# A change to a kernel

A Trainium2 kernel in raw Bass. Each change is traced through the code before it is run; then its result is given, and at the end why.

## The inputs

The reference program's inputs, by name, type and shape:

~~~text
x: float32 [6250, 96]
src: int32 [200000]
dst: int32 [200000]
edge_attr_96: float32 [200000, 96]
L0_gnn_W: float32 [96, 96]
L0_gnn_att_src: float32 [96]
L0_gnn_att_dst: float32 [96]
L0_gnn_bias: float32 [96]
L1_gnn_W_pre: float32 [96, 96]
L1_gnn_b_pre: float32 [96]
L1_gnn_W1: float32 [96, 96]
L1_gnn_b1: float32 [96]
L1_gnn_W2: float32 [96, 96]
L1_gnn_b2: float32 [96]
~~~

## The kernel

This version passes the check below. Parts that the changes do not touch are left out, as marked.

~~~python
from contextlib import ExitStack
import concourse.bass as bass
from concourse import mybir
FP32 = mybir.dt.float32
INT32 = mybir.dt.int32
INT16 = mybir.dt.int16
BF16 = mybir.dt.bfloat16
ALU = mybir.AluOpType
ACT = mybir.ActivationFunctionType
AX = mybir.AxisListType
P = 128
TILES = 8
SLOTS = 5
RING = 3
WIN = 72
SLIM = 40
# ... lines 17 to 19 left out
SLOPE = 0.2
EPS = 1e-5
CB = 4
BOOKED = 5
# ... lines 24 to 29 stand in the diff
    GE = P * TILES
    GROUPS = -(-E // GE)
    ROUNDS = (GROUPS - 1) // SLOTS
    LAST = GROUPS - 1
    LAST_E = E - LAST * GE
    LAST_T = next(t for t in range(1, TILES + 1) if LAST_E % t == 0 and LAST_E // t <= P)
    assert LAST == ROUNDS * SLOTS and LAST_T == TILES // 2
    D1 = D + 1
    D2 = D + 2
# ... lines 39 to 41 left out
    assert LAST_N <= P and CHUNKS % RING == 1
    FULL = N // P
    NP = CHUNKS * CN
    assert NP >= N + WIN
    SLIM_G = SLIM_ROUNDS * SLOTS
    TG = GROUPS - SLIM_G
    TAB_G = (SLIM_G, TG)
    EVEN = TG // 16 * 16
    assert SLIM_G <= TG <= P and 1 < SLIM_ROUNDS < ROUNDS and EVEN < TG - 1
    MB = 3
    MN = MB * P
    MCHUNKS = -(-(FULL + 1 - CB) // MB)
    REST_B = FULL + 1 - MCHUNKS * MB
    assert REST_B == CB == 4
# ... lines 56 to 58 left out
    assert 0 < LAST_P < N - FULL * P
    STORED = 16 * (MCHUNKS + 5)
    DUE = 16
    assert MCHUNKS < DUE
    MAXW = -(-(N - 1) // SLIM)
    BITS = N.bit_length()
    ctx = ExitStack()
    with ctx:
        def sb(name, shape, dt=FP32):
            return ctx.enter_context(nc.sbuf_tensor(name, shape, dt))
        def sem(name):
            return ctx.enter_context(nc.semaphore(name))
        def sems(name, n):
# ... lines 72 to 77 stand in the diff
        acc = sb("acc", [D1, NP])
        x1 = sb("x1", [P, NP // P, D2])
        src_i = sb("src_i", [P, 2, SLOTS, TILES], INT32)
        src_last = sb("src_last", [P, LAST_T], INT32)
        dst_i = sb("dst_i", [P, 2, SLOTS, TILES], INT32)
        rows = sb("rows", [P, SLOTS, TILES * D2])
        attr = sb("attr", [P, SLOTS, TILES * D])
# ... lines 85 to 96 left out
        onehot_x = sb("onehot_x", [P, TILES * WIN])
        no_node = sb("no_node", [P, TILES], INT32)
# ... lines 99 to 119 left out
        rows_next = hot[:, :, :, :].rearrange("p s i e -> p (s i e)").bitcast(FP32)[:, 0:SLOTS * TILES * D2]\
# ... lines 121 to 133 left out
        dsts = attr[0:TG, :, :].rearrange("p s n -> p (s n)")[:, 0:2 * GE].bitcast(INT32)\
            .rearrange("p (k e) -> p k e", k=2)
        score = attr[:, :, :].rearrange("p s n -> p (s n)")[:, 0:SLOTS * TILES * WIN].rearrange("p (u n) -> p u n", u=SLOTS)
        further_other = attr[:, SLOTS - 1, 0:TILES * WIN]
        assert SLOTS * TILES * WIN <= (SLOTS - 1) * TILES * D
        low = sb("low", [TG, 2])
        high = sb("high", [TG, 2])
        steps_i = sb("steps_i", [TG, 2, MAXW], INT32)
        more = sb("more", [TG, 2, MAXW])
        extra = sb("extra", [TG, 2])
        line = sb("line", [1, 2, GROUPS])
        upto = sb("upto", [1, GROUPS])
        run = sb("run", [1, GROUPS])
        win_tab = sb("win_tab", [1, 3, GROUPS + 1], INT32)
        group_no = sb("group_no", [TG, 2], INT32)
        chunk_end = sb("chunk_end", [TG, MCHUNKS], INT32)
# ... lines 150 to 152 left out
        ready = onehot[0:1, :, :].rearrange("p s n -> p (s n)")[:, 0:ROUNDS * MCHUNKS]\
            .rearrange("p (r c) -> p r c", c=MCHUNKS)
        ready_n = sb("ready_n", [1, ROUNDS + 2])
        due_tab = sb("due_tab", [1, ROUNDS + 1], INT32)
# ... lines 157 to 160 left out
        assert max(b - a for a, b in zip(PIECE, PIECE[1:])) <= PART and ERA % HOTS == 0 and HC >= BOOKED * P
        key_i = sb("key_i", [P, NB], INT32)
# ... lines 163 to 167 left out
        assert at_got + BOOKED * D <= 2 * NP
        h32 = node[:, 0:at_tab].rearrange("p (a d) -> p a d", d=D)
        tab = node[:, at_tab:at_src].bitcast(BF16).rearrange("p (a k d) -> p a k d", k=3, d=D)
        src_all = node[:, at_src:at_src16].bitcast(INT32)
        src16 = node[:, at_src16:at_got].bitcast(INT16).rearrange("p (r e) -> p r e", r=3)
        got = node[:, at_got:at_got + BOOKED * D].rearrange("p (u d) -> p u d", d=D)
        pair = ctx.enter_context(nc.psum_tensor("pair", [P, 2, 512], FP32))
        bank = [ctx.enter_context(nc.psum_tensor(f"bank{i}", [P, 512], FP32)) if i not in (3, 4) else pair[:, i - 3, :]
                for i in range(8)]
        AT_LINES, AT_WINDOWS, AT_DUE, AT_SCORE = 5, 6, 8, 10
        assert AT_SCORE < CHUNKS - 1
        parts = [(0, 1), (1, 2), (2, 4), (4, 6), (6, 8), (8, CHUNKS - 1)]
        s_x = sems("s_x", len(parts) + 1)
        s_w0 = sem("s_w0")
        s_last = sem("s_last")
# ... lines 183 to 228 left out
        class Edge:
            def __init__(self, n):
                self.src = sems(f"e{n}_src", SLOTS)
                self.dst = sems(f"e{n}_dst", SLOTS)
                self.attr = sems(f"e{n}_attr", SLOTS)
                self.rows = sems(f"e{n}_rows", SLOTS)
                self.free = sem(f"e{n}_free")
                self.pad = sem(f"e{n}_pad")
                self.acc = sem(f"e{n}_acc")
# ... lines 238 to 258 left out
        g_src = sem("g_src")
# ... lines 260 to 264 left out
        e0, e1 = Edge(0), Edge(1)
        t0, tx = Top("t0"), Top("tx")
        x0_acc, x1_acc = sem("x0_acc"), sem("x1_acc")
        x0_v, x1_v = sem("x0_v"), sem("x1_v")
        e0_far = sem("e0_far")
        e0_part = sem("e0_part")
# ... lines 271 to 276 stand in the diff
        p_src, p_dst = bank[5][:, 0:TILES], bank[5][:, P:P + WIN]
        def p_slope(w, n=TILES):
            return pair[:, 0:n // (TILES // 2), 0:TILES // 2 * w].rearrange("p h (j n) -> p h j n", n=w)
        p_node, p_node2 = bank[6], bank[7]
        p_half, p_half2, p_half3 = (bank[6], bank[7]), (bank[5], bank[2]), (bank[0], bank[1])
        p_line = bank[7][0:1, 0:2 * GROUPS]
        p_begun = bank[7][0:2 * MCHUNKS, 2 * GROUPS:2 * GROUPS + TG]
        p_since = bank[7][0:1, 0:2 * MCHUNKS]
        p_acc1, px_acc1 = bank[6][0:D, MN:MN + WIN], bank[6][0:D, 0:WIN]
# ... lines 286 to 288 left out
        assert SLOTS <= 5 and MN + WIN <= 512
        def place0(u, it):
            return rows_next[:, u, :] if second(it) else rows[:, u, :]
        def rows0(u, it):
            return place0(u, it).rearrange("p (j d) -> p j d", j=TILES)
        def rows1(u):
            return rows[:, u, 0:TILES * D].rearrange("p (j d) -> p j d", j=TILES)
        def tiles_of(g):
            return LAST_T if g is LAST else TILES
        def wide(t, w, n=TILES):
            return t[:, 0:n * w].rearrange("p (j n) -> p j n", j=n)
        def over_tiles(t, w, n=TILES):
            return t[:, None, :].broadcast_to([P, n, w])
        def over_window(t, w, n=TILES):
            return t[:, 0:n, None].broadcast_to([P, n, w])
# ... lines 304 to 307 left out
        def columns(c):
            return bass.ds(c * CN, CN)
        def first(it):
            return isinstance(it, int) and it == 0
        def second(it):
            return isinstance(it, int) and it == 1
        def x_here(eng, c):
            for i, (a, b) in enumerate(parts):
# ... lines 316 to 319 left out
        def groups(eng, body, after_round=None, alone=0):
# ... lines 321 to 327 left out
            with eng.Fori(alone, SLIM_ROUNDS - 1) as it:
                one(it, SLIM, SLIM)
            one(SLIM_ROUNDS - 1, SLIM, WIN)
            with eng.Fori(SLIM_ROUNDS, ROUNDS - 1) as it:
                one(it, WIN, WIN)
            one(ROUNDS - 1, WIN, WIN)
            return body(LAST, ROUNDS, 0, (WIN,))
        def later(g, it, u, k):
            if it is ROUNDS or (it is ROUNDS - 1 and u + k > SLOTS):
                return None
            return g + k, it + (u + k) // SLOTS, (u + k) % SLOTS
        def named(it, u, ws):
            return f"{u}_{ws[0]}_{isinstance(it, int)}_{it is ROUNDS}_{first(it)}_{second(it)}"
        due_regs = {}
        def due_chunks(eng, k):
            return eng.value_load(due_tab[0:1, bass.ds(k, 1)], min_val=0, max_val=(MCHUNKS + 1) * DUE)
        def due(eng, k, body, packed=None):
            if packed is None:
                packed = due_chunks(eng, k)
            with eng.If((packed & (DUE - 1)) > 0):
# ... lines 348 to 352 left out
                with eng.Fori(0, eng.snap(n_reg, min_val=0, max_val=MCHUNKS)):
                    body(eng.snap(chunk_reg, min_val=0, max_val=MCHUNKS - 1))
                    eng.reg_add(chunk_reg, chunk_reg, 1)
        def rest(eng, body, last, packed=None):
            due(eng, ROUNDS, body, packed)
# ... lines 358 to 360 left out
        def nodes(c, blocks):
            return bass.ds(c * MN, blocks * P)
        def every_chunk(*stages):
            for t in range(-max(lead for lead, _ in stages), CHUNKS):
                for lead, body in stages:
# ... lines 366 to 371 stand in the diff
                at = (it % 2) * SLOTS * TILES + u * TILES
                return flat[:, at:at + TILES]
            at = eng.snap((it & 1) * (SLOTS * TILES) + u * TILES, min_val=0, max_val=(2 * SLOTS - 1) * TILES)
            return flat[:, bass.ds(at, TILES)]
        def rounds(eng, body, alone):
            for it in range(alone):
                body(it, it % 2)
            with eng.Fori(alone // 2, (ROUNDS - 1) // 2) as pair:
                for k in range(2):
                    body(pair * 2 + k, k)
            body(ROUNDS - 1, (ROUNDS - 1) % 2)
        assert (ROUNDS - 1) % 2 == 0 and ROUNDS % 2 == 1
# ... lines 384 to 401 stand in the diff
        MARKED = ((0, 1), (2, 3), (4,), (5, 6), (7,))
        FETCHED = ((0, 1), (2, 3), (4,), (5,), (6, 7))
        def piece(c):
            return slice(PIECE[c], PIECE[c + 1])
        class Steps:
            def __init__(self, eng, s, base, most):
                self.eng, self.s, self.base, self.n, self.most = eng, s, base, 0, most
            def step(self, ins):
                self.n += 1
                assert self.n <= self.most
# ... lines 412 to 415 left out
                self.n += 1
                self.eng.sem_inc(self.s, 1)
            def link(self, ins):
                self.step(ins)
# ... lines 420 to 425 stand in the diff
            def indices(u):
                sp.dma_start(src_i[:, 0, u, :], src[u * GE:(u + 1) * GE].rearrange("(p j) -> p j", j=TILES))\
                    .then_inc(e0.src[u], 16)
            def round_of(to, of, it, k, landed, ahead=0):
                sp.dma_start(to[:, k, :, :], of_round(of, it, ahead).rearrange("u (p j) -> p u j", j=TILES))\
                    .then_inc(landed, 16)
            indices(0)
            sp.dma_start(w0x[0:D, 0:D], w0).then_inc(s_w0, 16)
            sp.dma_start(att[:, 0:1], att_src.rearrange("(d a) -> d a", a=1)).then_inc(s_w0, 16)
            sp.dma_start(att[:, 1:2], att_dst.rearrange("(d a) -> d a", a=1)).then_inc(s_w0, 16)
            for i, (a, b) in enumerate(parts[:-1]):
# ... lines 437 to 443 left out
            round_of(dst_i, dst, 0, 0, e0.dst[0])
            sp.wait_ge(e0.src[0], 16)
            round_of(src_i, src, 1, 1, e0.src[0])
# ... lines 447 to 449 left out
            sp.dma_start(w2s[:, :], w2).then_inc(s_w, 16)
            sp.dma_start(b1s[:, :], b1.rearrange("(d a) -> d a", a=1)).then_inc(s_w, 16)
            sp.dma_start(b2s[:, :], b2.rearrange("(d a) -> d a", a=1)).then_inc(s_w, 16)
# ... lines 453 to 459 stand in the diff
                    sp.wait_ge(a_row, c + 1)
                    sp.dma_start(table0[bass.ds(c * CN, CN), :].rearrange("(b p) d -> p b d", p=P),
# ... lines 462 to 472 stand in the diff
                if it is ROUNDS - 1:
                    return
                if first(it):
                    sp.wait_ge(e0.dst[0], 16)
# ... lines 477 to 513 stand in the diff
            def store_end(dram, stored):
                for a, b in ((0, LAST_P), (LAST_P, N - FULL * P)):
                    sp.dma_start(dram[FULL * P + a:FULL * P + b, :], by_block(rowt[:, 0, :])[a:b, REST_B - 1, :])\
                        .then_inc(stored, 16)
            def load_table(c):
# ... lines 519 to 521 left out
                sp.dma_start(h32[:, a:full, :], table1[a * P:full * P, :].rearrange("(a p) d -> p a d", p=P))\
                    .then_inc(landed, 16)
                if full < b:
                    sp.dma_start(h32[0:N - FULL * P, FULL, :], table1[FULL * P:N, :]).then_inc(landed, 16)
            def load1(it, k):
                for u in range(SLOTS):
                    load_attr(it * SLOTS + u, it, u)
                    if u == 0 and not first(it):
                        load_booked_src(it)
                    if first(it) and u == SLOTS - 2:
                        sp.wait_ge(m_g, MCHUNKS + 1)
                        store_half(table1, m_st)
                        sp.wait_ge(m_g, MCHUNKS + 2)
                        store_end(table1, m_st)
                        load_booked_src(it)
                if it is not ROUNDS - 1:
                    load_round1(it, k)
                if first(it):
                    sp.wait_ge(h_zero, 1)
                    sp.wait_ge(m_st, STORED)
                    for c in range(ERA):
                        load_table(c)
            store_table()
# ... lines 545 to 557 stand in the diff
            store_end(out, f_st)
        @block.gpsimd
        def _(pool):
            pool.memset(ident[:, :], 0.0).then_inc(s_const, 1)
# ... lines 562 to 566 left out
            pool.iota(steps_i[:, 0, :], pattern=[[SLIM, MAXW]], base=SLIM, channel_multiplier=0)
            pool.iota(steps_i[:, 1, :], pattern=[[WIN, MAXW]], base=WIN, channel_multiplier=0).then_inc(s_const, 1)
            pool.iota(key_i[:, :], pattern=[[P, NB]], base=0, channel_multiplier=1)
            pool.iota(iota[:, 0:CN], pattern=[[1, CN]], base=0, channel_multiplier=0).then_inc(s_const, 1)
# ... lines 571 to 581 stand in the diff
                        pool.wait_ge(e0.src[u], 16)
                        for j in range(TILES):
                            row_gather(rows0(u, it)[:, j, 0:D], x, src_i[:, 0, u, j:j + 1], e0.rows[u])
                        continue
                    if u == 0:
                        pool.wait_ge(e0.src[0], 16 * (it + 1))
                        pool.sem_inc(g_go, 1)
                    if second(it):
# ... lines 590 to 592 left out
                        pool.wait_ge(e0.rows[u], 16 * TILES)
                    else:
                        pool.wait_ge(e0.acc, it * SLOTS + u + 1)
                        pool.sem_inc(g_go, 1)
                    for j in range(TILES):
                        row_gather(place0(u, it)[:, j * D2:(j + 1) * D2], table0, src_i[:, k, u, j:j + 1], e0.rows[u])
            def gather1(it, k):
                pool.wait_ge(e1.src[0], 16 * (it + 1))
# ... lines 601 to 615 stand in the diff
                for a, b in ((0, EVEN), (EVEN, n)):
                    act.dma_start(dsts[a:b, k, :],
                                  dst[(k * SLIM_G + a) * GE:(k * SLIM_G + b) * GE].rearrange("(p e) -> p e", e=GE))\
                        .then_inc(s_dsts, 16)
            tail = E - LAST * GE
            rep = 64
            assert (GE - tail) % rep == 0 and tail >= rep
            act.dma_start(dsts[TG - 1:TG, 1, 0:tail], dst[LAST * GE:E].rearrange("(p e) -> p e", p=1))\
                .then_inc(s_dsts, 16)
            act.dma_start(dsts[TG - 1:TG, 1, tail:GE].rearrange("p (a b) -> p a b", b=rep),
                          dst[E - rep:E].rearrange("(p a b) -> p a b", p=1, a=1)
                          .broadcast_to([1, (GE - tail) // rep, rep])).then_inc(s_dsts, 16)
# ... lines 628 to 634 left out
            def turned(c, u, r):
                act.wait_ge(a_t, c + 1)
                act.activation(acc[0:D, columns(c)], bank[6][0:D, :], ACT.Copy).then_inc(a_tc, 1)
# ... lines 638 to 642 left out
            every_chunk((1, turned), (0, columns0))
            act_lo = [act.alloc_register(f"window{u}") for u in range(SLOTS)]
            def away(g, it, u, w):
                first = act.value_load(win_tab[0:1, 0, bass.ds(g, 1)], min_val=0, max_val=(MAXW + 1) << BITS)
# ... lines 647 to 653 stand in the diff
                for j in range(tiles_of(g)):
                    last = act.activation(wide(other, w)[:, j, :], iota[:, bass.ds(lo, w)], ACT.Square,
                                          scale=FAR, bias=far_dst[:, u, j:j + 1])
                last.then_inc(t0.away, 1)
            def given(g, it, u, w):
                lo = act.snap(act_lo[u], min_val=0, max_val=N - 1)
                act.wait_ge(t0.shift, g + 1)
                act.activation(p_dst[:, 0:w], adst[:, bass.ds(lo, w)], ACT.Copy)
                if first(it):
                    act.wait_ge(e0_score, g + 1)
                else:
                    act.wait_ge(e0.rows[u], gathered(g, it))
# ... lines 666 to 670 left out
            def weights(g, it, u, ws):
# ... lines 672 to 677 left out
                further = act.value_load(win_tab[0:1, 1, bass.ds(g, 1)], min_val=0, max_val=MAXW)
                with act.If(further > 0):
                    before = act.value_load(win_tab[0:1, 2, bass.ds(g, 1)], min_val=0, max_val=GROUPS * MAXW)
                    with act.Fori(0, further) as k:
                        act.wait_ge(tx.score, before + k + 1)
                        act.activation(fade_x[:, 0:w], drop[:, 0:w], ACT.Exp)
                        act.activation(onehot_x[:, 0:TILES * w], further_score[:, 0:TILES * w], ACT.Exp).then_inc(tx.w, 1)
# ... lines 685 to 693 left out
            def middle(c, blocks=MB):
# ... lines 695 to 704 left out
                act.activation(x1[:, bass.ds(c * MB, blocks), 0:D], by_block(xs[:, 0, :])[:, 0:blocks, :], ACT.Copy)
# ... lines 706 to 708 left out
                act.activation(acc[0:D, nodes(c, blocks)], colw[0:D, 0, 0:blocks * P], ACT.Copy).then_inc(m_acc, 1)
# ... lines 710 to 714 left out
                store(table1, c, m_st)
            def store(dram, c, stored):
                act.dma_start(dram[bass.ds(c * MN, MN), :].rearrange("(b p) d -> p b d", p=P),
# ... lines 718 to 721 left out
            def middle_last(c):
                table_for(ACT.Tanh, 0)
                for k, (a, b) in enumerate(HALVES):
# ... lines 725 to 733 left out
                for k, (a, b) in enumerate(HALVES):
# ... lines 735 to 737 left out
                for k, (a, b) in enumerate(HALVES):
# ... lines 739 to 743 left out
                store_third(table1, m_st)
                act.wait_ge(m_colw, c + 2)
                act.activation(acc[0:D, nodes(c, REST_B)], colw[0:D, 0, 0:REST_B * P], ACT.Copy).then_inc(m_acc, 1)
                act.activation(x1[:, bass.ds(c * MB, REST_B), 0:D], by_block(xs[:, 0, :]), ACT.Copy)
# ... lines 748 to 792 left out
            def feed(g, it, u):
                here = dst_here(act, it, u)
                act.wait_ge(e1_msg, g + 1)
                act.wait_ge(e1.dst[0], loaded1(it, u))
                act.activation(p_dst1, here, ACT.Copy)
                act.wait_ge(e1.attr[u], loaded1(it, u))
                act.activation(p_attr, attr[:, u, :], ACT.Copy).then_inc(e1_fed, 1)
            def shorten_src(it):
                act.wait_ge(g_src, 16 * (it + 1))
# ... lines 802 to 805 left out
            def ahead(g, it, u, ws):
# ... lines 807 to 820 left out
            act.sem_inc(e1_msg, 1)
# ... lines 822 to 828 left out
        def _(pe):
            pe.wait_ge(s_w0, 16 * 3)
# ... lines 831 to 866 left out
            pe.sem_inc(e0.acc, SLOTS - 1)
            pe.matmul(p_acc0, zeros[:, 0:D1], zeros[:, 0:WIN], start=True, stop=True).then_inc(e0.acc, 1)
# ... lines 869 to 872 left out
            def spread_top(t, n, w, diag, to):
                pe.wait_ge(t.diag, n)
                pe.matmul(to[:, 0:w], ones[0:w, :], diag[0:w, 0:w], start=True, stop=True).then_inc(t.topb, 1)
# ... lines 876 to 880 left out
            def attend(g, it, u, ws):
# ... lines 882 to 884 left out
                further = pe.value_load(win_tab[0:1, 1, bass.ds(g, 1)], min_val=0, max_val=MAXW)
                with pe.If(further > 0):
                    before = pe.value_load(win_tab[0:1, 2, bass.ds(g, 1)], min_val=0, max_val=GROUPS * MAXW)
                    with pe.Fori(0, further) as k:
                        turn_top(tx, before + k + 1)
                        spread_top(tx, before + k + 1, w, further_diag, px_topb)
                        pe.wait_ge(tx.w, before + k + 1)
                        window_sum(px_acc0, onehot_x[:, :], it, u, range(TILES), w).then_inc(x0_acc, 1)
                        pe.wait_ge(x0_v, (before + k + 1) * 11)
                pe.wait_ge(t0.w, g + 2)
                pe.wait_ge(e0.free, g + SLOTS)
                window_sum(p_acc0, onehot[:, u, :], it, u, range(tiles_of(g)), w, tiles_of(g)).then_inc(e0.acc, 1)
# ... lines 897 to 923 left out
            def middle_last(c):
                for k, (a, b) in enumerate(HALVES):
# ... lines 926 to 931 left out
                for k, (a, b) in enumerate(HALVES):
# ... lines 933 to 937 left out
                for k, (a, b) in enumerate(HALVES):
# ... lines 939 to 945 left out
            pe.matmul(p_acc1, zeros[:, 0:D], zeros[:, 0:WIN], start=True, stop=True).then_inc(e1.acc, 1)
            def window1(total, hot, u, counted, w, most=TILES):
                for j in range(most):
                    last = pe.matmul(total[:, 0:w], rows1(u)[:, j, :], wide(hot, w)[:, j, :],
                                     start=j == 0, stop=j == most - 1)
                last.then_inc(counted, 1)
            def fetch(it, c):
                pe.wait_ge(g_hot, it * ERA + c + 1)
                if first(it):
# ... lines 955 to 957 left out
                for i, a in enumerate(range(PIECE[c], PIECE[c + 1])):
                    for t in range(BOOKED):
# ... lines 960 to 962 left out
            def final(c, blocks=MB):
                pe.wait_ge(f_var, c + 1)
                pe.matmul(p_node[0:D, 0:blocks * P], w1s[:, :], acc[0:D, nodes(c, blocks)], start=True, stop=True)\
# ... lines 966 to 974 left out
            def gather_sum(g, it, u, ws):
                w = ws[0]
                if g is LAST:
                    unread(10)
# ... lines 979 to 994 stand in the diff
                    for c in FETCHED[u]:
                        fetch(it, c)
            groups(pe, gather_sum, alone=1)
            left = due_chunks(pe, ROUNDS)
            pe.wait_ge(e1.free, GROUPS + SLOTS)
            def final_last(c):
                for k, half in enumerate(HALVES):
                    if k == 0:
                        pe.wait_ge(f_var, c + 1)
                    pe.matmul(p_half[k][0:D, 0:HALF * P], w1s[:, :],
                              acc[0:D, c * MN + half[0] * P:c * MN + half[1] * P], start=True, stop=True).then_inc(f_y1, 1)
                for k, half in enumerate(HALVES):
# ... lines 1007 to 1009 left out
                for k, (a, b) in enumerate(HALVES):
# ... lines 1011 to 1017 left out
        def _(v):
            v.sem_inc(e0.free, SLOTS - 1)
            v.sem_inc(e1.free, SLOTS - 1)
# ... lines 1021 to 1027 left out
            v.memset(src_last[:, :], 0)
# ... lines 1029 to 1033 left out
            v.memset(rows[:, :, :].rearrange("p s (j d) -> p (s j) d", d=D2)[:, :, D:D1], 1.0)
            v.wait_ge(s_fill, 2)
            v.wait_ge(s_w0, 16 * 3)
# ... lines 1037 to 1047 left out
            def rows_made(c, u, r):
                x_here(v, c)
                chunk = x1[:, bass.ds(c * CB, CB), :]
                v.tensor_tensor(by_block(rowu[:, u, :]), chunk[:, :, 0:D],
                                w0src[:, None, :].broadcast_to([P, CB, D]), ALU.mult).then_inc(a_v, 1)
                v.wait_ge(a_v, c + 1)
                v.tensor_reduce(chunk[:, :, D1], by_block(rowu[:, u, :]), AX.X, ALU.add).then_inc(a_row, 1)
            spare = attr[:, SLOTS - 1, :].rearrange("p (j d) -> p j d", j=TILES)
            def score_column(u):
                v.wait_ge(e0.rows[u], 16 * TILES)
                v.tensor_tensor(spare, rows0(u, 0)[:, :, 0:D], w0src[:, None, :].broadcast_to([P, TILES, D]), ALU.mult)\
# ... lines 1059 to 1061 left out
            def spans():
# ... lines 1063 to 1069 left out
                v.tensor_tensor(more[:, :, :], high[:, :, None].broadcast_to([TG, 2, MAXW]),
                                steps_i[:, :, :], ALU.is_ge).then_inc(s_v, 1)
                v.tensor_tensor(begun[:, :, :], low[:, None, :].broadcast_to([TG, MCHUNKS, 2]),
                                chunk_end[:, :, None].broadcast_to([TG, MCHUNKS, 2]), ALU.is_lt).then_inc(s_v, 1)
                v.wait_ge(s_v, 4)
                v.tensor_tensor(begun[:, :, :], begun[:, :, :], group_no[:, None, :].broadcast_to([TG, MCHUNKS, 2]),
# ... lines 1076 to 1083 left out
            def windows_made():
# ... lines 1085 to 1088 left out
                v.tensor_copy(win_tab[:, 1, 0:GROUPS], line[:, 1, :])
                v.scalar_tensor_tensor(win_tab[:, 0, 0:GROUPS], line[:, 1, :], float(1 << BITS), line[:, 0, :], ALU.mult, ALU.add)
                v.tensor_tensor_scan(upto[:, :], run[:, :], line[:, 1, :], 0.0, ALU.mult, ALU.add).then_inc(s_v, 1)
                v.wait_ge(s_v, 5)
                v.tensor_tensor(win_tab[:, 2, 0:GROUPS], upto[:, :], line[:, 1, :], ALU.subtract).then_inc(s_tab, 1)
            def due_made():
# ... lines 1095 to 1104 left out
                v.tensor_reduce(ready_n[:, 1:ROUNDS + 1], ready[:, :, :], AX.X, ALU.add).then_inc(s_v, 1)
# ... lines 1106 to 1130 left out
            def window(u, name):
# ... lines 1132 to 1139 left out
                further = v.snap(further_reg, True, min_val=0, max_val=MAXW)
# ... lines 1141 to 1177 left out
            def attend(g, it, u, ws):
                w = ws[0]
                lo, further, prev = window(u, "0_" + named(it, u, ws))
# ... lines 1181 to 1199 left out
                v.wait_ge(e0.free, g + SLOTS - 1)
                st.link(v.tensor_tensor(acc[:, before_here], acc[:, before_here], fade[:, (u - 1) % SLOTS, 0:w], ALU.mult))
                v.wait_ge(e0.acc, g + SLOTS)
                v.tensor_tensor(acc[:, before_here], acc[:, before_here], p_acc0[:, 0:w], ALU.add)\
                    .then_inc(e0.free, 1)
# ... lines 1205 to 1208 left out
                with v.If(further > 0):
                    before = v.value_load(win_tab[0:1, 2, bass.ds(g, 1)], min_val=0, max_val=GROUPS * MAXW)
                    v.reg_mov(at_reg, lo)
                    with v.Fori(0, further) as k:
                        v.wait_ge(t0.w, g + 2)
                        v.wait_ge(e0.free, g + SLOTS)
                        v.reg_add(at_reg, at_reg, w)
                        at = v.snap(at_reg, min_val=0, max_val=N - 1)
                        nx = v.snap(before + k, min_val=0, max_val=GROUPS * MAXW)
                        there = bass.ds(at, w)
# ... lines 1219 to 1268 left out
            def middle(c, blocks=MB):
                st = Steps(v, m_v, c * 8, 8)
                v.tensor_copy(colv[:, 0, 0:blocks * P], acc[:, nodes(c, blocks)]).then_inc(m_col, 1)
# ... lines 1272 to 1317 left out
            def middle_due(it):
                v.wait_ge(e0.free, it * SLOTS + 2 * SLOTS - 1)
                due(v, it, middle)
            v.wait_ge(s_w, 16 * 8)
            ahead = Steps(v, e0.v, 0, AHEAD0)
# ... lines 1323 to 1331 left out
            v.wait_ge(e0.acc, GROUPS + SLOTS)
            v.wait_ge(e0.free, GROUPS + SLOTS - 1)
            v.tensor_tensor(acc[:, bass.ds(prev, WIN)], acc[:, bass.ds(prev, WIN)], fade[:, 0, :], ALU.mult).then_inc(s_v, 1)
            v.wait_ge(s_v, 9)
            v.tensor_tensor(acc[:, bass.ds(prev, WIN)], acc[:, bass.ds(prev, WIN)], p_acc0, ALU.add).then_inc(e0.free, 1)
            v.wait_ge(e0.free, GROUPS + SLOTS)
            rest(v, middle, middle_last, left)
            v.memset(h32[:, FULL, :], 0.0)
            v.memset(src_all[:, BOOKED * P:HC], 0).then_inc(h_zero, 1)
# ... lines 1341 to 1365 left out
            def marked(g, it, u, lo, w):
                v.wait_ge(e1_fed, g + 1)
                v.tensor_tensor(wide(onehot[:, u, :], w), over_window(p_dst1, w),
                                over_tiles(iota[:, bass.ds(lo, w)], w), ALU.is_equal).then_inc(e1_hot, 1)
            def multiplied(it, u, tiles):
                v.wait_ge(e1.rows[u], gathered1(it, u))
                return v.tensor_tensor(rows[:, u, 0:tiles * D], rows[:, u, 0:tiles * D], p_attr[:, 0:tiles * D], ALU.mult)
            def multiplied_fetched(it, u):
                v.wait_ge(g_out, it * 2 + (u > 0))
                at = slice((TILES - 1) * D, TILES * D)
                return v.tensor_tensor(rows[:, u, at], got[:, u, :], p_attr[:, at], ALU.mult)
            def added(g, prev, w):
                v.wait_ge(e1.acc, g + 1)
                here = bass.ds(prev, w)
                v.tensor_tensor(acc[0:D, here], acc[0:D, here], p_acc1[:, 0:w], ALU.add).then_inc(e1.free, 1)
            def message(g, it, u, ws):
                w = ws[0]
                lo, further, prev = window(u, "1_" + named(it, u, ws))
                if booked(it, u) and u == 0:
# ... lines 1385 to 1388 left out
                    multiplied_fetched(it, u).then_inc(e1_msg, 1)
                    taken(it, range(1, BOOKED))
                else:
# ... lines 1392 to 1394 left out
                    multiplied(it, u, tiles_of(g) - booked(it, u)).then_inc(e1_msg, 1)
                    added(g, prev, w)
                after = None if g is LAST else load_window(g + 1)
                with v.If(further > 0):
                    before = v.value_load(win_tab[0:1, 2, bass.ds(g, 1)], min_val=0, max_val=GROUPS * MAXW)
                    v.reg_mov(at_reg, lo)
                    with v.Fori(0, further) as k:
                        v.reg_add(at_reg, at_reg, w)
                        at = v.snap(at_reg, min_val=0, max_val=N - 1)
                        v.tensor_tensor(wide(onehot_x, w), over_window(dst_here(v, it, u), w),
                                        over_tiles(iota[:, bass.ds(at, w)], w), ALU.is_equal).then_inc(x1_hot, 1)
                        v.wait_ge(x1_acc, before + k + 1)
                        v.wait_ge(e1.free, g + SLOTS)
                        v.tensor_tensor(acc[0:D, bass.ds(at, w)], acc[0:D, bass.ds(at, w)], px_acc1[:, 0:w], ALU.add)\
                            .then_inc(x1_v, 1)
                        v.wait_ge(x1_v, before + k + 1)
# ... lines 1411 to 1436 left out
            def final_due(it):
                v.wait_ge(e1.free, it * SLOTS + 2 * SLOTS - 1)
# ... lines 1439 to 1442 left out
            v.wait_ge(e1.acc, GROUPS + 1)
            v.wait_ge(e1.free, GROUPS + SLOTS - 1)
            v.tensor_tensor(acc[0:D, bass.ds(prev, WIN)], acc[0:D, bass.ds(prev, WIN)], p_acc1, ALU.add)\
                .then_inc(e1.free, 1)
            v.wait_ge(e1.free, GROUPS + SLOTS)
            def final_last(c):
                st = Steps(v, f_v, c * 7, 9)
                for k, half in enumerate(HALVES):
                    v.wait_ge(f_g2, c + 1 + k)
                    v.tensor_tensor(colv[0:D, 0, cols(half)], colv[0:D, 0, cols(half)],
                                    acc[0:D, c * MN + half[0] * P:c * MN + half[1] * P], ALU.add).then_inc(f_s, 1)
# ... lines 1454 to 1481 left out
~~~

## The check

Each version is built for the chip and then run in the instruction-level simulator with its race detector on. The run must end, and the outputs must be finite and agree with the reference within bounds. A version can fail by a data race, a semaphore race, a deadlock, NaN or inf, wrong values, a read of memory that it has not written, or a refusal by the build. The simulator fills memory that was never written with NaN and refuses most reads of bytes that still belong to an earlier tile. The race detector takes semaphore waits and drains, with what follows from them, as order. Queue order serves between TensorE's matmuls and transposes, except in the row-tile case below; on another engine it does not order a compute instruction's write after an earlier compute instruction's read, whatever the distance. It also counts as data races, when nothing orders them, two engines on one PSUM bank and 32-partition quadrant, reads included; two matmuls from different row tiles of one tiling mode into one bank and quadrant; and two Pool instructions in which different Q7 cores both read or both write the same 16 partitions, the cores being counted from each operand's start partition. A wait on an engine's compute instruction covers its earlier compute instructions. Most reads of SBUF or PSUM bytes last written under another tensor's name are refused, padding included.

## Change 1, to the kernel above

~~~diff
--- before.py
+++ after.py
@@ -24,6 +24,7 @@
 PART = 7
 ROW3, ROW3_PITCH = 214, 216
 HOTS = 2
+LAST_ROWS = (128, 128, 64)
 def gnn(nc, x, src, dst, edge_attr, w0, att_src, att_dst, bias0, w_pre, b_pre, w1, b1, w2, b2, out):
     N, D = x.shape
     E = src.shape[0]
@@ -72,6 +73,7 @@
             return [sem(f"{name}{i}") for i in range(n)]
         table0 = nc.dram_tensor("table0", (N, D2), FP32, kind="Internal").ap()
         table1 = nc.dram_tensor("table1", (N, D), FP32, kind="Internal").ap()
+        fetch_src = nc.dram_tensor("fetch_src", (ROUNDS, BOOKED * P), INT32, kind="Internal").ap()
         iota = sb("iota", [P, NP], mybir.dt.int16)
         node = sb("node", [P, 2 * NP])
         adst, peak = node[:, 0:NP], node[:, NP:2 * NP]
@@ -271,6 +273,8 @@
         e0_score = sem("e0_score")
         e1_hot, e1_msg, x1_hot = sem("e1_hot"), sem("e1_msg"), sem("x1_hot")
         e1_fed = sem("e1_fed")
+        g_picked, PICKED = s_w0, 16 * 4
+        assert BOOKED == SLOTS
         p_top, p_topb, p_newp = bank[0][0:WIN, 0:P], bank[1][:, 0:WIN], bank[1][:, P:P + WIN]
         px_topb = bank[1][:, 2 * P:2 * P + WIN]
         p_acc0, px_acc0 = bank[2][0:D1, 0:WIN], bank[2][0:D1, P:P + WIN]
@@ -366,6 +370,8 @@
                     c = t + lead
                     if 0 <= c < CHUNKS:
                         body(c, c % RING, c // RING)
+        def summed(g):
+            return g + 2
         def dst_here(eng, it, u):
             flat = dst_i[:, :, :, :].rearrange("p b u j -> p (b u j)")
             if isinstance(it, int):
@@ -384,18 +390,16 @@
         def of_round(t, it, ahead=0):
             return t[bass.ds((it + ahead) * SLOTS * GE, SLOTS * GE)].rearrange("(u e) -> u e", e=GE)
         def gathered(g, it):
-            return 16 * (TILES * it + (LAST_T if g is LAST else TILES))
+            return 16 * (TILES * it + (len(LAST_ROWS) if g is LAST else TILES))
         def booked(it, u):
             return u < BOOKED and it is not ROUNDS and not first(it)
         def loaded1(it, u):
-            if u >= BOOKED:
-                return 16 * (it + 1)
-            return 32 * ROUNDS if it is ROUNDS else 32 * it + 16
+            return 16 * (it + 1 + (it is ROUNDS))
         def gathered1(it, u):
             if u >= BOOKED:
                 return 16 * TILES * (it + 1)
             if it is ROUNDS:
-                return 16 * ((TILES - 1) * (ROUNDS - 1) + TILES + LAST_T)
+                return 16 * ((TILES - 1) * (ROUNDS - 1) + TILES + len(LAST_ROWS))
             return 16 * ((TILES - 1) * it + TILES)
         def fetching(it):
             return it is not ROUNDS and it is not ROUNDS - 1
@@ -420,6 +424,7 @@
                 self.wait()
             def done(self):
                 assert self.n == self.most
+        assert sum(LAST_ROWS) == LAST_E and len(LAST_ROWS) <= LAST_T
         block = ctx.enter_context(nc.Block())
         @block.sync
         def _(sp):
@@ -453,7 +458,8 @@
             sp.dma_start(w0x[D:D1, 0:D], bias0.rearrange("(a d) -> a d", a=1)).then_inc(s_w, 16)
             sp.wait_ge(s_fill, 2)
             sp.dma_start(acc[D:D1, :].rearrange("o (a b) -> o a b", b=P), ones[0:NP // P, :]).then_inc(s_w, 16)
-            sp.dma_start(src_last[0:LAST_E // LAST_T, :], src[LAST * GE:E].rearrange("(p j) -> p j", j=LAST_T))\
+            sp.dma_start(src_last[:, 0:2], src[LAST * GE:LAST * GE + 2 * P].rearrange("(p j) -> p j", j=2)).then_inc(s_last, 16)
+            sp.dma_start(src_last[0:LAST_E - 2 * P, 2:3], src[LAST * GE + 2 * P:E].rearrange("(p j) -> p j", j=1))\
                 .then_inc(s_last, 16)
             def store_table():
                 with sp.Fori(0, CHUNKS - 1) as c:
@@ -462,11 +468,20 @@
                                  x1[:, bass.ds(c * CB, CB), :]).then_inc(a_st, 16)
                 sp.wait_ge(a_row, CHUNKS)
                 sp.dma_start(table0[(CHUNKS - 1) * CN:N, :], x1[0:LAST_N, (CHUNKS - 1) * CB, :]).then_inc(a_st, 16)
+            def last_pieces(to, of, width):
+                cut = 2 * P
+                for a, b, rows_n, j in ((LAST * GE, LAST * GE + cut, P, 2), (LAST * GE + cut, E, LAST_E - cut, 1)):
+                    at = 0 if j == 2 else 2
+                    there = to[0:rows_n, at * width:(at + j) * width]
+                    if width == 1:
+                        yield there, of[a:b].rearrange("(p j) -> p j", j=j)
+                    else:
+                        yield there, of[a:b, :].rearrange("(p j) d -> p (j d)", j=j)
             def load_last(e):
                 sp.dma_start(dst_i[:, 1, 0, :], no_node[:, :]).then_inc(e.pad, 16)
                 sp.wait_ge(e.pad, 16)
-                sp.dma_start(dst_i[0:LAST_E // LAST_T, 1, 0, 0:LAST_T],
-                             dst[LAST * GE:E].rearrange("(p j) -> p j", j=LAST_T)).then_inc(e.dst[0], 16)
+                for to, of in last_pieces(dst_i[:, 1, 0, :], dst, 1):
+                    sp.dma_start(to, of).then_inc(e.dst[0], 16)
             def load0(it, k):
                 if not first(it):
                     sp.wait_ge(e0.acc, (it + 1) * SLOTS)
@@ -477,37 +492,30 @@
                 round_of(dst_i, dst, it, 1 - k, e0.dst[0], 1)
                 if not first(it):
                     round_of(src_i, src, it, 1 - k, e0.src[0], 1)
+                if second(it):
+                    pick_fetch_src()
+            def pick_fetch_src():
+                sp.dma_start(fetch_src.rearrange("r (e j) -> (r e) j", j=1),
+                             src[0:ROUNDS * SLOTS * GE].rearrange("(e j) -> e j", j=TILES)[:, TILES - 1:TILES],
+                             allow_slow_non_contiguous=True).then_inc(g_picked, 16)
             def load_round1(it, k):
-                near = TILES - 1
-                cut = near * P
                 if first(it):
                     sp.wait_ge(e1.src[0], 16)
                     sp.wait_ge(e1.dst[0], 16)
-                sp.dma_start(src_i[:, 1 - k, :, 0:near], of_round(src, it, 1)[:, 0:cut].rearrange("u (p j) -> p u j", j=near))\
-                    .then_inc(e1.src[0], 16)
-                sp.dma_start(dst_i[:, 1 - k, :, 0:near], of_round(dst, it, 1)[:, 0:cut].rearrange("u (p j) -> p u j", j=near))\
-                    .then_inc(e1.dst[0], 16)
-                sp.dma_start(dst_i[:, 1 - k, :, near:TILES], of_round(dst, it, 1)[:, cut:GE].rearrange("u (p j) -> p u j", j=1),
-                             allow_slow_non_contiguous=True)\
-                    .then_inc(e1.dst[0], 16)
+                round_of(src_i, src, it, 1 - k, e1.src[0], 1)
+                round_of(dst_i, dst, it, 1 - k, e1.dst[0], 1)
             def load_attr(g, it, u):
-                cut = P * (TILES - 1)
-                sp.wait_ge(e1.free, g + 1)
                 if first(it):
-                    sp.dma_start(attr[:, u, :], edge_attr[bass.ds(g * GE, GE), :].rearrange("(p j) d -> p (j d)", j=TILES))\
-                        .then_inc(e1.attr[u], 16)
-                    return
-                sp.dma_start(attr[:, u, 0:(TILES - 1) * D],
-                             edge_attr[bass.ds(g * GE, cut), :].rearrange("(p j) d -> p (j d)", j=TILES - 1))\
-                    .then_inc(e1.attr[u], 16)
-                sp.dma_start(attr[:, u, (TILES - 1) * D:TILES * D], edge_attr[bass.ds(g * GE + cut, P), :])\
+                    sp.wait_ge(e1.free, g + 1)
+                else:
+                    sp.wait_ge(e1.acc, summed(g - SLOTS))
+                sp.dma_start(attr[:, u, :], edge_attr[bass.ds(g * GE, GE), :].rearrange("(p j) d -> p (j d)", j=TILES))\
                     .then_inc(e1.attr[u], 16)
             def load_booked_src(it):
                 sp.wait_ge(g_src16, it + 1)
                 ahead = 0 if it is ROUNDS - 1 else 1
-                far = of_round(src, it, ahead)[:, P * (TILES - 1):GE].rearrange("(o u) e -> o u e", o=1)
-                sp.dma_start(src_all[:, 0:BOOKED * P].rearrange("p (u e) -> p u e", e=P),
-                             far.broadcast_to([P, SLOTS, P])).then_inc(g_src, 16)
+                sp.dma_start(src_all[:, 0:BOOKED * P],
+                             fetch_src[bass.ds(it + ahead, 1), :].broadcast_to([P, BOOKED * P])).then_inc(g_src, 16)
             def store_half(dram, stored):
                 sp.dma_start(dram[MCHUNKS * MN:MCHUNKS * MN + HALF * P, :].rearrange("(b p) d -> p b d", p=P),
                              by_block(rowt[:, 0, :])[:, 0:HALF, :]).then_inc(stored, 16)
@@ -545,13 +553,14 @@
             rounds(sp, load0, alone=2)
             load_last(e0)
             sp.wait_ge(e0.free, GROUPS + SLOTS)
+            sp.wait_ge(g_picked, PICKED)
             round_of(src_i, src, 0, 0, e1.src[0])
             round_of(dst_i, dst, 0, 0, e1.dst[0])
             rounds(sp, load1, alone=2)
-            sp.wait_ge(e1.free, LAST + 1)
+            sp.wait_ge(e1.acc, summed(LAST - SLOTS))
             load_last(e1)
-            sp.dma_start(attr[0:LAST_E // LAST_T, 0, 0:LAST_T * D],
-                         edge_attr[LAST * GE:E, :].rearrange("(p j) d -> p (j d)", j=LAST_T)).then_inc(e1.attr[0], 16)
+            for to, of in last_pieces(attr[:, 0, :], edge_attr, D):
+                sp.dma_start(to, of).then_inc(e1.attr[0], 16)
             sp.wait_ge(f_o, MCHUNKS + 1)
             store_half(out, f_st)
             sp.wait_ge(f_o, MCHUNKS + 2)
@@ -571,11 +580,11 @@
             pool.wait_ge(s_const, 4)
             def row_gather(to, table, at, landed):
                 pool.indirect_dma_start(to, None, table, bass.IndirectOffsetOnAxis(ap=at, axis=0)).then_inc(landed, 16)
-            def gather_last(e, free, table, width):
-                pool.wait_ge(s_last, 16)
-                pool.wait_ge(free, LAST + 1)
-                for j in range(LAST_T):
-                    row_gather(rows[:, 0, j * width:(j + 1) * width], table, src_last[:, j:j + 1], e.rows[0])
+            def gather_last(e, table, width):
+                pool.wait_ge(s_last, 32)
+                pool.wait_ge(e.acc, LAST + 1 if e is e0 else summed(LAST - SLOTS))
+                for j, n in enumerate(LAST_ROWS):
+                    row_gather(rows[0:n, 0, j * width:(j + 1) * width], table, src_last[0:n, j:j + 1], e.rows[0])
             def gather0(it, k):
                 for u in range(SLOTS):
                     if first(it):
@@ -601,15 +610,15 @@
                 pool.sem_inc(g_go, 1)
                 for u in range(SLOTS):
                     if not first(it):
-                        pool.wait_ge(e1.free, it * SLOTS + u + 1)
+                        pool.wait_ge(e1.acc, summed(it * SLOTS + u - SLOTS))
                         pool.sem_inc(g_go, 1)
                     for j in range(TILES - booked(it, u)):
                         row_gather(rows[:, u, j * D:(j + 1) * D], table1, src_i[:, k, u, j:j + 1], e1.rows[u])
             rounds(pool, gather0, alone=2)
-            gather_last(e0, e0.acc, table0, D2)
+            gather_last(e0, table0, D2)
             pool.wait_ge(m_st, STORED)
             rounds(pool, gather1, alone=2)
-            gather_last(e1, e1.free, table1, D)
+            gather_last(e1, table1, D)
         @block.scalar
         def _(act):
             for k, n in ((0, TG), (1, TG - 1)):
@@ -647,7 +656,7 @@
                 act.reg_alu(act_lo[u], first, (1 << BITS) - 1, ALU.bitwise_and)
                 lo = act.snap(act_lo[u], min_val=0, max_val=N - 1)
                 here = dst_here(act, it, u)
-                act.wait_ge(e0.dst[0], 16 * (it + 1))
+                act.wait_ge(e0.dst[0], 16 * (it + 1 + (it is ROUNDS)))
                 act.activation(far_dst[:, u, :], here, ACT.Copy, scale=-FAR).then_inc(e0_far, 1)
                 act.wait_ge(e0_far, g + 1)
                 act.wait_ge(t0.shift, g + 1)
@@ -979,16 +988,17 @@
                 elif it is ROUNDS - 1 and u == SLOTS - 1:
                     pe.wait_ge(g_out, (ROUNDS - 1) * 2 + 1)
                     unread(12)
+                further = pe.value_load(win_tab[0:1, 1, bass.ds(g, 1)], min_val=0, max_val=MAXW)
+                with pe.If(further > 0):
+                    before = pe.value_load(win_tab[0:1, 2, bass.ds(g, 1)], min_val=0, max_val=GROUPS * MAXW)
+                    with pe.Fori(0, further) as k:
+                        pe.wait_ge(e1_msg, g + 2)
+                        pe.wait_ge(x1_hot, before + k + 1)
+                        window1(px_acc1, onehot_x[:, :], u, x1_acc, w)
                 pe.wait_ge(e1_hot, g + 1)
                 pe.wait_ge(e1_msg, g + 2)
                 pe.wait_ge(e1.free, g + SLOTS)
                 window1(p_acc1, onehot[:, u, :], u, e1.acc, w, tiles_of(g))
-                further = pe.value_load(win_tab[0:1, 1, bass.ds(g, 1)], min_val=0, max_val=MAXW)
-                with pe.If(further > 0):
-                    before = pe.value_load(win_tab[0:1, 2, bass.ds(g, 1)], min_val=0, max_val=GROUPS * MAXW)
-                    with pe.Fori(0, further) as k:
-                        pe.wait_ge(x1_hot, before + k + 1)
-                        window1(px_acc1, onehot_x[:, :], u, x1_acc, w)
                 if u == SLOTS - 1:
                     due(pe, it, final)
                 if fetching(it):
~~~

### Trace

1. The hunks in order.
   - LAST_ROWS = (128, 128, 64) is new.
   - DRAM `fetch_src` (ROUNDS, 640) is new.
   - `g_picked` aliases `s_w0` with target 64.
   - `summed(g)` = g + 2.
   - `gathered`, `loaded1` and `gathered1` get new counts.
   - `src_last` loads in two pieces.
   - `last_pieces` serves dst and attr.
   - `pick_fetch_src` is added in round 1.
   - `load_round1` and `load_attr` use whole tiles.
   - `load_booked_src` reads `fetch_src`.
   - Several `e1.free` waits become `e1.acc` waits.
   - `gather_last` has three gathers.
   - Act's `e0.dst[0]` target changes.
   - In `gather_sum`, the further windows move ahead of the main window (bank 6).

2. Last group sizes. The sum assert gives LAST_E = 320. The smallest t with 320 % t == 0 and 320 // t <= 128 is 4, so LAST_T = 4 = TILES // 2 and 3 <= 4 holds. Columns 0:2 hold edges 0..255 as p*2+j, and column 2 holds edges 256..319 on partitions 0..63. The src, dst and attr pieces use the same split, so indices, targets and attributes agree.

3. Does the ungathered part do harm? Tile 3, and tile 2 on partitions 64..127, keep rows from round ROUNDS-1 in slot 0. Those bytes are written under the name `rows` and hold ordinary earlier values. `load_last` first fills dst with `no_node`, waits for `e.pad`, then writes the real entries. Layer 1's equality mask therefore gives zero times an old value. Layer 0 drives the distance term from the same `no_node`. The masking formula is partly left out, but padding already depended on it.

4. Last-group counts. `e0.dst[0]` gets 16*ROUNDS from rounds, then 32, total 16*(ROUNDS+2), as act now waits. `e1.dst[0]` and `e1.attr[0]` reach the same total, which `loaded1` returns for ROUNDS. `e0.rows[0]` ends at 16*(8*ROUNDS+3). `e1.rows[0]` gets 8 gathers in round 0, 7 in each of ROUNDS-1 rounds, then 3, matching `gathered1`. `s_last` totals 32, which the pool waits for in full.

5. The semaphore alias. The three weight loads bring `s_w0` to 48, and PE and Vector wait for 48. The fourth DMA is issued in load0 with it = 1, after SP waits for `e0.acc` >= 10. That count needs PE and Vector well past their 48 waits. SP later waits for 64, which needs all four. The printed waits cannot be met by a wrong increment.

6. `fetch_src` contents. The source view takes element 7 of each 8 over ROUNDS*5*1024 edges, giving ROUNDS*640 elements, the destination size. Element (5r+u)*128+p is edge p*8+7 of group u in round r. Full-tile loads put that edge in tile 7 of partition p, so `got`, attr and dst agree. Round 0 loads row 1, a middle round r loads r+1, and ROUNDS-1 reloads itself, in bounds. GROUPS is at most 256, so ROUNDS <= 51 and there are at most 32640 short runs; even on one engine that is below the 65,535 the Trainium skill's DMA page gives for SP. SP waits for 64 before any read, so completion is ordered.

7. `e1.acc` against `e1.free`. PE's zero matmul gives `e1.acc` = 1, and window1(g) gives g+2. For G = 5, slot 0, the wait is summed(0) = 2, the main window of group 0. For LAST it is the window of LAST-5, also slot 0. Before that window, act has copied attr and dst (`e1_fed`), Vector has made the mask and product (`e1_hot`, `e1_msg`), and gathers have landed (`e1.rows`). The further windows now precede it on PE, so their row reads are covered. Their masks read dst before `x1_hot`, which PE waits for.

8. `load_round1(it)` overwrites buffer 1-k after `load_attr` of u = 4 waits for 5*it+1, the window of group 5*it-1, the last user of that buffer. Dst and src readers are covered by the chain of step 7. For it = 0 the initial loads are waited for at 16. The first-round attr loads keep the `e1.free` wait.

9. Can the moved loop deadlock? Vector sends e1_msg g+2 and adds the previous window after `e1.acc` >= g+1 (in a booked slot 0 the addition comes first), then raises `x1_hot` and waits for `x1_acc`. PE's further loop needs e1_msg g+2 and `x1_hot`, both sent before Vector waits. No cycle results.

10. Bank 6 before a further window. `px_acc1` is columns 0:WIN and `p_acc1` columns MN:MN+WIN, on the same partitions. `x1_hot` for k = 0 follows `added(g)` on Vector, so that read of `p_acc1` is covered. For k >= 1 it follows `x1_v` of k-1.

11. Bank 6 after the last further window. Vector reads `px_acc1` once `x1_acc` arrives. PE goes on to the main window behind e1_hot g+1, e1_msg g+2 and e1.free g+5. The last two are met before this read. In the old order, PE had to pass `e1_hot` before Vector's `x1_acc` wait could end, so that mask also precedes the loop. PE does not wait for `x1_v` here, unlike layer 0's `x0_v` wait. The Trainium skill's PSUM page makes PE against Vector on one bank and quadrant a collision even at different columns. Whenever `further > 0`, this is an unordered pair.

12. Does the check enter that branch? It depends on whether a group's dst span exceeds 40 or 72. Both loops are behind a runtime If, and the table lines giving the count depend on the input. The separate SLIM rounds and two widths look fitted to this graph's spans, which would make the branch a fallback. The printed lines do not settle it.

13. Weighing. On the ordinary path the counts, layouts and slot reuse close, the riskiest new access being the early refill of `rows` and `attr`, closed by `e1.acc` >= summed(g - SLOTS). The conditional collision of step 11 is the one real fault and would be a data race if a group needs a further window. The forecast leans to a pass, on the expectation that the fitted windows leave the branch unused, with a race as the main alternative.

Verdict before the run: it passes the check (chance of passing: 59 in 100).

### Result

The version failed with a semaphore race.

~~~text
SemaphoreRace: SP (I-277) increments semaphore 197:e1_src0 from 48 to 64 and is not ordered after Pool (I-1341)'s wait for it >= 48, which can be met by SP (I-198) (incremented it to 48) and also by this update: on hardware the wait may pass after either.
~~~

## Trying a fix

`e1_src0` is `e1.src[0]`. The first load brings it to 16, and `load_round1` of rounds 0, 1 and 2 to 32, 48 and 64. So I-198 is round 1's load, I-277 is round 2's, and Pool's wait for 48 opens `gather1` in round 2. In `load_attr` the change replaced `e1.free >= g + 1` by `e1.acc >= summed(g - SLOTS)`. For group 14 that is 11, the window of group 9, which needs only round 1's gathers. The old target 15 came from `added(10)`, which follows the product of group 10's gathered tiles, its gathers and so Pool's wait. Order after round 2's consumers is needed; `e1.dst[0]` loses it too, against `feed(10)`. One wait for `e1.free >= (it + 1) * SLOTS` in `load_round1` serves both and leaves the earlier attribute refills alone.

~~~diff
--- before.py
+++ after.py
@@ -503,4 +503,6 @@
                     sp.wait_ge(e1.src[0], 16)
                     sp.wait_ge(e1.dst[0], 16)
+                else:
+                    sp.wait_ge(e1.free, it * SLOTS + SLOTS)
                 round_of(src_i, src, it, 1 - k, e1.src[0], 1)
                 round_of(dst_i, dst, it, 1 - k, e1.dst[0], 1)
~~~

Both next-round loads now follow the first product of the current round, hence Pool's source wait and the copy engine's target wait. No deadlock should arise: group 5 * it needs nothing that `load_round1(it)` brings, and the next attribute wait already implies this count. Vector alone raises `e1.free`, in order. The main risk is the bank 6 pair of step 11, which shows only if a group needs a further window, besides orders in left-out lines. Chance of passing: 76 in 100.

The patched version passed the check.

The run confirms that the added wait orders the raise to 64; it does not test the `e1.dst[0]` part alone, and the patched version was not run on a chip. The patch cures the fault and gives up only some lead of the next round's index loads. That `added(10)` follows that product rests partly on left-out lines, which the try does not say. The try's "Order after round 2's consumers is needed" is too strict: order after the landing of round 1's load, which Pool's wait counted, would also have made the raise to 64 safe. The bank 6 pair remains: PE could wait for `x1_v` in the further loop.

## Why change 1 failed

The rule behind the message is that an increment past a wait's value must be ordered after that wait, or after the increments it counted. The window of group 9, for which SP waited, proves neither Pool's wait for 48 nor the landing of round 1's load. The wait on `e1.free` in `load_attr` protected these lines before, because it reached into the round that had just begun.

A chip is exposed too. The Trainium skill's DMA page says that with two DMAs in flight on one semaphore, the later one's engine completions can fill the earlier one's count. Pool could then read stale indices. The long gap makes this unlikely but does not order it; not run.

The trace in hindsight. Step 8 went wrong. It read "`load_round1(it)` overwrites buffer 1-k after `load_attr` of u = 4 waits for 5*it+1" and tested only whether the buffer's last readers were done. It assumed that a free buffer also meant the semaphore could be raised.

Step 4 checked final totals, and step 7 checked data reuse. Neither placed Pool's next wait against SP's next increment. Setting that increment beside the wait in `gather1` would have shown it.

Step 13's "the one real fault" is therefore false, and so is its claim that the counts close on the ordinary path. Step 11's conditional bank 6 overlap is separate. The patched version leaves those lines alone, so it still has the overlap wherever `further > 0`. Its pass gives no evidence that this pair is ordered.

To carry over. When a change moves a DMA issuer's wait to an earlier event, check buffer reuse and also the semaphore that the next DMA raises: for each wait for its current count, that event, or another wait or an explicit drain of the issuer before that DMA, must prove either that the wait has passed or that the increments it counts have landed.
